# A change to a kernel

A Trainium2 kernel in raw Bass. Each change is traced through the code before it is run; then its result is given, and at the end why.

## The inputs

From the reference program:

~~~python
kernel_name = 'mk_perceiver_d2_seqx_r4_c8f04e'
~~~

The reference program's inputs, by name, type and shape:

~~~text
x: float32 [2, 256, 256]
ctx_1024: float32 [2, 4096, 256]
mask_1x1xSxS2_ik0: int32 [1, 1, 256, 4096]
L0_attn_W_DQ: float32 [256, 32]
L0_attn_b_DQ: float32 [32]
L0_attn_W_UQ: float32 [32, 1024]
L0_attn_b_UQ: float32 [1024]
L0_attn_W_DKV: float32 [256, 32]
L0_attn_b_DKV: float32 [32]
L0_attn_W_UK: float32 [32, 1024]
L0_attn_b_UK: float32 [1024]
L0_attn_W_UV: float32 [32, 1024]
L0_attn_b_UV: float32 [1024]
L0_attn_W_QR: float32 [32, 256]
L0_attn_b_QR: float32 [256]
L0_attn_W_KR: float32 [256, 32]
L0_attn_b_KR: float32 [32]
L0_attn_W_O: float32 [1024, 256]
L0_attn_b_O: float32 [256]
L0_ffn_gate_w: float32 [8, 256]
L0_ffn_we_gate: float32 [8, 256, 688]
L0_ffn_we_up: float32 [8, 256, 688]
L0_ffn_we_down: float32 [8, 688, 256]
L0_ffn_sw_gate: float32 [256, 688]
L0_ffn_sw_up: float32 [256, 688]
L0_ffn_sw_down: float32 [688, 256]
L1_xattn_w_out: float32 [256, 256]
L1_xattn_b_out: float32 [256]
L1_attn_Wq: float32 [256, 256]
L1_attn_bq: float32 [256]
L1_attn_Wk: float32 [256, 256]
L1_attn_bk: float32 [256]
L1_attn_Wv: float32 [256, 256]
L1_attn_bv: float32 [256]
L1_ffn_sim_matrix: float32 [256, 16]
L1_ffn_gates: float32 [16]
L1_ffn_q_proj: float32 [16, 256, 64]
L1_ffn_k_proj: float32 [16, 256, 64]
L1_ffn_v_proj: float32 [16, 256, 64]
L1_ffn_o_proj: float32 [16, 64, 256]
~~~

## The kernel

This version passes the check below. Parts that the changes do not touch are left out, as marked.

~~~python
from contextlib import ExitStack
import numpy as np
import concourse.bass as bass
from concourse import mybir
ALU = mybir.AluOpType
ACT = mybir.ActivationFunctionType
AX = mybir.AxisListType
F32 = mybir.dt.float32
BF16 = mybir.dt.bfloat16
I32 = mybir.dt.int32
P = 128
B, S, D = 2, 256, 256
T = B * S
TT = T // P
DC = D // P
CTX = 4096
QT = S // P
# ... lines 18 to 28 left out
E3, F3, TOP = 8, 688, 2
FT = (F3 + P - 1) // P
FLAST = F3 - (FT - 1) * P
MOST3 = T // P
BLOCKS3 = TOP * T // P + E3 - 1
# ... lines 34 to 39 stand in the diff
NEG_ROWS = slice(32, 34)
GROUPS = 8
# ... lines 42 to 44 left out
KT4 = CTX // P
RING = 4
MAXES = GROUPS
# ... lines 48 to 54 left out
Q_PARTS = (0, 1, None, 0, 2, None, 1, 0)
Q_TERMS = [[n for n, part in enumerate(Q_PARTS) if part == k] for k in range(3)]
SLAB_LOADS = 10
NF = D // 2 + 1
E6, HD6 = 16, 64
# ... lines 60 to 66 stand in the diff
LOGIT6, NORM6 = 320, 448
HEAD6, SCORE6, AV6, PT6, MIX6, OUT6 = (4, 5), (7, 6), (7, 6), ((4, 3), (5, 7)), ((3, 0), (0, 3)), ((2, 2), (7, 5))
# ... lines 69 to 77 left out
class Arena:
    def __init__(self, tensor, start, end):
        self.t, self.at, self.end = tensor, start, end
    def take(self, shape, dt=F32, parts=(0, P), at=None):
        if at is not None:
            self.at = at
        size = 2 if dt == BF16 else 4
        n = int(np.prod(shape)) * size
        n = (n + 3) // 4 * 4
        v = self.t[parts[0]:parts[1], self.at // 4:(self.at + n) // 4]
        self.at += n
        assert self.at <= self.end, (self.at, self.end)
        if dt != F32:
            v = v.bitcast(dt)
        if len(shape) == 1:
            return v
        names = "abcd"[:len(shape)]
        return v.rearrange(f"p ({' '.join(names)}) -> p {' '.join(names)}",
                           **dict(zip(names[1:], shape[1:])))
class Link:
    def __init__(self, eng, sem):
        self.eng, self.sem, self.base, self.k = eng, sem, 0, 0
# ... lines 100 to 109 left out
def build(nc, a, out):
    ctx = ExitStack()
    with ctx:
        def sb(name, shape, dt=F32):
            return ctx.enter_context(nc.sbuf_tensor(name, shape, dt))
        def sem(name):
            return ctx.enter_context(nc.semaphore(name))
# ... lines 117 to 119 left out
        y_dram = nc.dram_tensor("y_by_token", (TOP * T + BLOCKS3 * P, D), F32, kind="Internal").ap()
        ways_dram = nc.dram_tensor("ways_sorted", (BLOCKS3 * P, 2), I32, kind="Internal").ap()
        fold_dram = nc.dram_tensor("fold_kept", (P, 3 * DC * 2 * NF), F32, kind="Internal").ap()
        brow_dram = nc.dram_tensor("bias_kept", (1, 3 * 2 * NF), F32, kind="Internal").ap()
        ones_dram = nc.dram_tensor("ones_row", (1, CTX), BF16, kind="Internal").ap()
        bank = ctx.enter_context(nc.psum_tensor("bank", [P, 8, 512], F32))
        x = sb("x", [P, TT, D])
        xn = sb("xn", [P, TT, D])
        xnT = sb("xnT", [P, DC, T])
        ident = sb("ident", [P, P])
        identb = sb("identb", [P, P], BF16)
        ones = sb("ones", [P, P])
        tri = sb("tri", [P, P])
        causal = sb("causal", [P, P])
        rev = sb("rev", [P, 16])
        stats = sb("stats", [P, TT, 6])
        moments = sb("moments", [P, TT, 2])
        var_eps = sb("var_eps", [P, TT])
        rstd = sb("rstd", [P, TT])
# ... lines 139 to 146 left out
        small = sb("small", [P, 8])
        square6 = sb("square6", [P, TT + E6])
# ... lines 149 to 154 stand in the diff
        room3 = sb("room3", [P, BLOCKS3, E3])
        count3 = sb("count3", [P, 4, E3])
        base3 = sb("base3", [P, TT, E3])
        spread3 = sb("spread3", [P, TOP, TT, E3])
        slot3f = sb("slot3f", [P, TOP, TT])
        slot3 = sb("slot3", [P, TOP * TT], I32)
# ... lines 161 to 164 left out
        ways3 = sb("ways3", [P, BLOCKS3, 2], I32)
        no_way3 = sb("no_way3", [P, BLOCKS3, 2], I32)
        place3 = sb("place3", [P, TOP * TT + 3])
        onesb = sb("onesb", [P, CTX // P], BF16)
        total = 181504
        region = sb("region", [P, total // 4])
# ... lines 171 to 185 left out
        summer = sb("summer", [P, DH4 + 1])
        A1 = Arena(region, slot_at(5), slot_at(7))
# ... lines 188 to 199 left out
        A1 = Arena(region, fold_at, fold_at + 12 * H2 * DK)
        uT2 = [A1.take([T]) for s in range(2)]
        p2 = [A1.take([QT, S]) for s in range(RING2)]
        A1 = Arena(region, tail_at, total)
# ... lines 204 to 207 left out
        zeros = A1.take([D])
# ... lines 209 to 214 left out
        A1 = Arena(region, tail_at, total)
# ... lines 216 to 219 left out
        A1 = Arena(region, both, total)
        silu = [A1.take([T]) for s in range(2)]
        hid = [A1.take([T]) for s in range(2)]
        xb = [xn[:, s, :] for s in range(XRING)]
# ... lines 224 to 229 stand in the diff
        qT4 = A1.take([U4, S], BF16)
# ... lines 231 to 237 stand in the diff
        q_rest = A1.take([TT, D])
        A1 = Arena(region, at, total)
        prob4 = [A1.take([2, S]) for s in range(PROBS)]
        sums_at = S
        pv_sb = [A1.take([S + QT * (DH4 + 1)]) for s in range(2)]
        bo4 = A1.take([D])
        A1 = Arena(region, A1.at + 1024, total)
# ... lines 245 to 248 left out
        flat = xnT[:, :, :].rearrange("p c t -> p (c t)")
        qmax4 = [flat[:, s * P:(s + 1) * P].bitcast(BF16) for s in range(RING)]
        junk = [flat[:, RING * P:2 * RING * P].bitcast(BF16), A1.take([2 * CH], BF16)]
        o4 = xn[:, :, :].rearrange("p t d -> p (t d)").rearrange("p (q e) -> p q e", q=QT)
# ... lines 253 to 259 stand in the diff
        fold_made = A3.take([3, DC, 2 * NF])
        assert A3.at <= slot_at(2) + KT4 // 2 * D * 4
        A3 = Arena(region, slot_at(2), ctx0_end)
        idft = A3.take([DC, D])
        fold = A3.take([3, DC, 2 * NF])
        brow = A3.take([3, 2 * NF])
        spec = A3.take([3, TT, 2 * NF])
        A3 = Arena(region, slot_at(1), slot_at(2))
# ... lines 268 to 273 left out
        A3 = Arena(region, mask_at, shared_at)
# ... lines 275 to 277 left out
        A1 = Arena(region, qT4_end, ctx1_end)
# ... lines 279 to 281 left out
        A1 = Arena(region, ctx0_end, qT4_end)
# ... lines 283 to 289 left out
        A1 = Arena(region, shared_at, slot_at(1))
# ... lines 291 to 296 left out
        dve_link = sem("dve_link")
        setup, identb_ready = sem("setup"), sem("identb_ready")
        ln_var, ln_rstd, xn_ready, xnT_psum, xnT_ready = (
            sem("ln_var"), sem("ln_rstd"), sem("xn_ready"), sem("xnT_psum"), sem("xnT_ready"))
# ... lines 301 to 317 left out
        v_blank = sem("v_blank")
        logit3_psum, slab_ones, o4_unit = sem("logit3_psum"), sem("slab_ones"), sem("o4_unit")
        in_w3, in_experts = sem("in_w3"), sem("in_experts")
        logit3, exp3 = sem("logit3"), sem("exp3")
        rows_zeroed, mask_moved = sem("rows_zeroed"), sem("mask_moved")
# ... lines 323 to 329 stand in the diff
        gate_psum, up_psum, silu_ready, hid_ready = (
            sem("gate_psum"), sem("up_psum"), sem("silu_ready"), sem("hid_ready"))
        y3_psum, y3_added = sem("y3_psum"), sem("y3_added")
        in_ctx, in_wout = [sem(f"in_ctx{b}") for b in range(B)], sem("in_wout")
        q_rows_ready, qT_psum, qT_ready = sem("q_rows_ready"), sem("qT_psum"), sem("qT_ready")
        slab_loaded = [sem(f"slab_loaded{s}") for s in range(RING)]
# ... lines 336 to 343 left out
        in_w5, fold_psum, fold_ready = sem("in_w5"), sem("fold_psum"), sem("fold_ready")
        later_queries = sem("later_queries")
# ... lines 346 to 364 left out
        def q_term(b, n):
            return q_rows[:, b * QT:(b + 1) * QT, :, n * DH4:(n + 1) * DH4]
        @block.sync
        def _(sp):
# ... lines 369 to 411 left out
                            *(a[n][e] for n in ("L0_ffn_we_gate", "L0_ffn_we_up", "L0_ffn_we_down")))
            load_expert(shared3, in_w3, a["L0_ffn_sw_gate"], a["L0_ffn_sw_up"], a["L0_ffn_sw_down"])
# ... lines 414 to 419 stand in the diff
            sp.wait_ge(mask_ready, QT)
            sp.dma_start(mask_dram, maskN_made.rearrange("p q k -> p (q k)")).then_inc(mask_moved, 16)
# ... lines 422 to 430 left out
            def load_rows(i):
                sp.dma_start(xb[i % XRING], rows_dram[i * P:(i + 1) * P, :]).then_inc(xb_in[i % XRING], 16)
            def load_slab(s, u):
                for n, part in enumerate(K_PARTS):
                    if part is not None:
                        sp.dma_start(slab[s][n * DH4:(n + 1) * DH4, :],
                                     keys_dram[part, bass.ds(u * DH4, DH4), :]).then_inc(slab_loaded[s], 16)
            def load_max_queries(s, u):
                mine = qT4[:, bass.ds(u, 1), :].rearrange("p o q -> p (o q)")
                sp.dma_start(qmax4[s][0:4 * DH4, :], mine[0:4 * DH4, :]).then_inc(slab_loaded[s], 16)
                sp.dma_start(qmax4[s][4 * DH4:6 * DH4, :], mine[0:2 * DH4, :]).then_inc(slab_loaded[s], 16)
                sp.dma_start(qmax4[s][6 * DH4:7 * DH4, :], mine[0:DH4, :]).then_inc(slab_loaded[s], 16)
# ... lines 443 to 446 left out
            def load_mask(c):
                q, k = c // 2, c % 2 * (CTX // 2)
                o = q * CTX + k
                sp.dma_start(maskN[:, q, k:k + CTX // 2], mask_dram[:, o:o + CTX // 2]).then_inc(mask_moved, 16)
            sp.wait_ge(rows_sent, 16 * TOP * TT)
            for i in range(XRING):
                load_rows(i)
            sp.wait_ge(ways_moved, 16 * TOP * TT)
            sp.dma_start(ways3[:, :, :], ways_dram.rearrange("(j p) w -> p j w", p=P)).then_inc(rows_zeroed, 16)
            for i in range(BLOCKS3):
                if i + XRING < BLOCKS3:
                    sp.wait_ge(xbT_psum, i + 1)
# ... lines 459 to 465 stand in the diff
                    load_mask(i - 2 * MOST3)
                if i == 3 * MOST3:
                    for n, name in enumerate("kvq"):
                        sp.dma_start(w5[:, n, :, :], a["L1_attn_W" + name].rearrange("(c p) n -> p c n", p=P)).then_inc(in_w5, 16)
                        sp.dma_start(b5[:, n, :], a["L1_attn_b" + name].rearrange("(c p) -> p c", p=P),
# ... lines 471 to 495 stand in the diff
                    sp.wait_ge(score4, HALVES * RING * i + HALVES * (s + 1))
                    load_slab(s, RING * i + s + RING)
                    load_max_queries(s, RING * i + s + RING)
            sp.wait_ge(v_ready, H4)
            sp.dma_start(fold, fold_dram.rearrange("p (n c f) -> p n c f", n=3, c=DC)).then_inc(in_w5, 16)
            sp.dma_start(brow, brow_dram.rearrange("o (n f) -> o n f", n=3).broadcast_to([P, 3, 2 * NF])).then_inc(in_w5, 16)
            sp.dma_start(idft[:, 0, :], a["c_idft"][0:P, :]).then_inc(in_w5, 16)
            sp.dma_start(idft[1:P, 1, :], a["c_idft"][P + 1:D, :]).then_inc(in_w5, 16)
            sp.dma_start(idft[0:1, 1, :], a["c_idft"][D:D + 1, :]).then_inc(in_w5, 16)
# ... lines 505 to 513 left out
            sp.dma_start(wo6, a["L1_ffn_o_proj"].rearrange("e d n -> (e d) n").rearrange("(j p) n -> p j n", p=P))\
              .then_inc(in_w5, 16)
# ... lines 516 to 520 left out
        def _(pool):
            nc.gpsimd.memset(minus_half[:, :], -0.5).then_inc(setup, 1)
            nc.gpsimd.memset(half[:, :], 0.5).then_inc(setup, 1)
            nc.gpsimd.memset(ones[:, :], 1.0).then_inc(setup, 1)
            pool.wait_ge(setup, 3)
            nc.gpsimd.memset(zeros, 0.0).then_inc(setup, 1)
# ... lines 527 to 535 left out
            def inverse_root(n, t0=0, t1=TT):
                pool.wait_ge(ln_var, n + 1)
                nc.gpsimd.tensor_tensor(out=rstd[:, t0:t1], in0=var_eps[:, t0:t1], in1=minus_half[:, t0:t1], op=ALU.pow)\
                  .then_inc(ln_rstd, 1)
            inverse_root(0)
            with pool.Fori(0, B) as b:
                with pool.Fori(0, NCH // B // 2) as j:
                    for s in range(2):
                        pool.wait_ge(low_ready, b * (NCH // B) + 2 * j + s + 1)
                        for part in range(3):
                            pool.dma_start(
                                keys_dram[part, bass.ds(b * D, D), bass.ds((2 * j + s) * CH, CH)]
                                .rearrange("(c p) f -> p c f", p=P),
# ... lines 549 to 555 stand in the diff
                                        xn[:, k % TT, :], None).then_inc(rows_sent, 16)
            pool.wait_ge(slots_ready, 3)
# ... lines 558 to 570 stand in the diff
                nc.gpsimd.tensor_tensor(out=x[:, later, :], in0=x[:, later, :], in1=got3[:, c, later, :], op=ALU.add)\
# ... lines 572 to 591 stand in the diff
                  .then_inc(v_ready, 1)
            pool.wait_ge(v_ready, 2)
            for u in range(2, U4):
                b, o = u // H4, u % H4 * DH4
# ... lines 596 to 599 left out
                nc.gpsimd.tensor_copy(vaug[u % 2][:, :, 0:DH4], ctx_nat[b][:, :, o:o + DH4]).then_inc(v_ready, 1)
# ... lines 601 to 612 left out
        def _(act):
            def norm_out(n):
                act.wait_ge(xnT_psum, n + 1)
                nc.scalar.activation(xnT[:, :, :], bank[:, 0:2, :], ACT.Copy).then_inc(xnT_ready, 1)
# ... lines 617 to 668 left out
            def queries_out(h):
                act.wait_ge(u2_psum, h + 1)
                nc.scalar.activation(uT2[h % 2][0:COLS2, :], bank[0:COLS2, 3, :], ACT.Copy).then_inc(u2_ready, 1)
# ... lines 672 to 680 left out
            def mask_out(g):
                act.wait_ge(maskT_psum, g + 1)
                nc.scalar.activation(maskT[:, 4 * g:4 * g + 4, :].rearrange("p a b -> p (a b)"), bf16_bank(3),
                                     ACT.Copy).then_inc(maskT_ready, 1)
            def values_out(g):
                act.wait_ge(o2_psum, UNITS2 // 2 * (g + 1))
                nc.scalar.activation(oT2[:, g, :], bank[:, 5 if g == 0 else 2, :], ACT.Copy).then_inc(o2_ready, 1)
# ... lines 688 to 698 left out
                    values_out(0)
# ... lines 700 to 706 stand in the diff
                act.wait_ge(gate_psum, f + 1)
                nc.scalar.activation(silu[f % 2][0:m, :], bank[0:m, f % 2, :], ACT.Silu).then_inc(silu_ready, 1)
            for i in range(BLOCKS3):
# ... lines 710 to 714 left out
                turned = bank[:, 4:6, :].rearrange("p a b -> p (a b)")
# ... lines 716 to 747 stand in the diff
                    act.wait_ge(o4_unit, u - 2)
                nc.scalar.activation(pv_sb[s % 2], bank[:, 7, 0:S + QT * (DH4 + 1)], ACT.Copy).then_inc(pv_copied, 1)
            def o4T_out(b):
                act.wait_ge(o4T_psum, b + 1)
                nc.scalar.activation(o4T[:, :, b * S:(b + 1) * S], bank[:, T5[b], :].rearrange("p (c q) -> p c q", c=DC),
                                     ACT.Copy).then_inc(o4T_ready, 1)
            def batch_norm_out(n, b, o=T5[1]):
                act.wait_ge(xnT_psum, n + 1)
                nc.scalar.activation(xnT[:, :, b * S:(b + 1) * S], bank[:, o, :].rearrange("p (c q) -> p c q", c=DC),
                                     ACT.Copy).then_inc(xnT_ready, 1)
# ... lines 758 to 764 left out
            def softmax_numerators(s, u, first=False, last=False):
                for n in range(HALVES):
# ... lines 767 to 775 left out
                    nc.scalar.activation(prob4[n % PROBS].rearrange("p a b -> p (a b)"), bank[:, SCORE4[n], :],
                                         ACT.Exp, scale=SCALE4).then_inc(exp4_ready, 1)
# ... lines 778 to 852 left out
        def _(pe):
            mm = nc.tensor.matmul
            def spin(b, n):
                for _ in range(n):
                    mm(bank[:, b, 0:P], ident[:, :], ident[:, :], start=True, stop=True, skip_group_check=True)
# ... lines 858 to 1031 left out
            def down3(f):
                m = P if f < FT - 1 else FLAST
                pe.wait_ge(hid_ready, f + 1)
                for t in range(TT):
                    last = mm(bank[:, 4 + t // 2, (t % 2) * D:(t % 2 + 1) * D], hid[f % 2][0:m, t * P:(t + 1) * P],
                              shared3[2][0:m, f, :], start=(f == 0 and t % 2 == 0), stop=(f == FT - 1),
                              skip_group_check=True)
                if f == FT - 1:
                    last.then_inc(y3_psum, 1)
            def ranks():
                pe.wait_ge(chosen_ready, 1)
                pe.wait_ge(in_const, 16 * N_CONST)
                chosen = pick[:, 4, :, 0:E3]
                mm(bank[:, 6, 0:TT * E3], tri[:, :], chosen, start=True, stop=False, skip_group_check=True)
# ... lines 1046 to 1051 stand in the diff
            for f in range(FT):
                m = P if f < FT - 1 else FLAST
# ... lines 1054 to 1063 left out
            def rows_T(i):
                pe.wait_ge(xb_in[i % XRING], 16 * (i // XRING + 1))
# ... lines 1066 to 1091 left out
            def down_rows(i, owner):
                pe.wait_ge(hT_ready, i + 1)
                if i > 0:
                    pe.wait_ge(by_ready, i)
# ... lines 1096 to 1101 left out
                last.then_inc(y3_psum, 1)
            def fold_weights(n):
                for o in range(DC):
                    for c in range(DC):
# ... lines 1106 to 1116 stand in the diff
            owner = owner_of(0)
            rows_T(0)
            pe.wait_ge(in_experts, 64 * E3)
            for i in range(BLOCKS3):
                gate_up(i, owner)
                if i > 0:
                    down_rows(i - 1, before)
# ... lines 1124 to 1147 stand in the diff
                last.then_inc(qT_psum, 1)
            def max_pair(s, u, m):
                q, c = m % 2, 2 * (m // 2)
                b = 3 + 2 * (m % 2)
                k = u * MAXES + m
# ... lines 1153 to 1258 left out
            def batch_norm_T(rows, norms, o=T5[1]):
                pe.wait_ge(xn_ready, norms)
# ... lines 1261 to 1275 left out
            def last_unit(j, whole):
# ... lines 1277 to 1279 left out
                elif j == 2 and not whole:
                    batch_norm_T(xn5[0], 5, T5[0])
                elif j == 2:
                    pe.wait_ge(in_w5, 16 * N_W5[2])
                    pe.wait_ge(xnT_ready, 4)
                    spectra(0)
# ... lines 1286 to 1302 stand in the diff
            pe.wait_ge(qT_ready, 2 * TT)
# ... lines 1304 to 1309 stand in the diff
                    unit(s, RING * i + s, i + 1)
            for s in range(RING - 1):
                unit(s, U4 - RING + s, U4 // RING, False, RING - 1 - s)
# ... lines 1313 to 1317 left out
            sum_rows(RING - 1, U4 - 1).then_inc(oT_psum, 1)
            pe.wait_ge(sim_sq, 1)
            pe.wait_ge(spec_ready, 2)
            for c in range(DC):
                last = mm(bank[:, 3, NORM6:NORM6 + E6], ones[:, :], sim2[:, c, :], start=(c == 0), stop=(c == DC - 1),
                          skip_group_check=True)
# ... lines 1324 to 1483 left out
        def _(dve):
# ... lines 1485 to 1495 left out
            def layer_scale(n, ts, rows=None):
                dve.wait_ge(ln_rstd, n + 1)
                for t in ts:
                    to = xn[:, t, :] if rows is None else rows[:, t - ts[0], :]
                    last = v.tensor_scalar(to, x[:, t, :], moments[:, t, 0:1], rstd[:, t:t + 1],
                                           ALU.subtract, ALU.mult)
                last.then_inc(xn_ready, 1)
                dve.wait_ge(xn_ready, norms_by_dve(n))
# ... lines 1504 to 1530 left out
            v.tensor_copy(identb[:, :], ident[:, :]).then_inc(identb_ready, 1)
# ... lines 1532 to 1537 left out
            NK = TOP * TT
            v.tensor_scalar(place3[:, 0:NK], rev[:, 0:NK], -1.0, 16.0, ALU.mult, ALU.add)
            link(v.tensor_reduce(place3[:, NK:NK + 1], tri[:, :], AX.X, ALU.add))
            v.tensor_scalar(place3[:, NK + 1:NK + 2], place3[:, NK:NK + 1], -float(NK), float(TOP * T), ALU.mult, ALU.add)
            link(v.tensor_scalar(place3[:, NK + 2:NK + 3], place3[:, NK:NK + 1], float(BLOCKS3), float(TOP * T - BLOCKS3),
# ... lines 1543 to 1548 stand in the diff
                if 3 <= c < 11:
                    q, k = (c - 3) // 4, (c - 3) % 4 * 1024
                    last = v.tensor_scalar(maskN_made[:, q, k:k + 1024], mask_raw[:, q, k:k + 1024], 0.0, MASKED,
                                           ALU.is_equal, ALU.mult)
                    if k == 3 * 1024:
                        last.then_inc(mask_ready, 1)
            def turn1(b, i):
                for s in range(SLOTS1):
# ... lines 1557 to 1561 left out
                    v.tensor_tensor(rest[r], ctxT[r], split[r][:, 0, :, :], ALU.subtract).then_inc(rest_ready, 1)
# ... lines 1563 to 1568 left out
                xs = x[:, b * QT:(b + 1) * QT, :]
                v.tensor_tensor(xs, xs, bank[:, 4:6, 0:D], ALU.add).then_inc(x_added1, 1)
# ... lines 1571 to 1582 left out
            def max2(n):
                dve.wait_ge(score2, n + 1)
                v.tensor_reduce(sm2[n % RING2][:, 0, :], bank[:, SCORE2[n % 3], :].rearrange("p (q k) -> p q k", q=QT),
                                AX.X, ALU.max, negate=True).then_inc(nmax2, 1)
# ... lines 1587 to 1601 left out
            for t in range(0, TT, 2):
                dve.wait_ge(y2_psum, t + 2)
                xs = x[:, t:t + 2, :]
# ... lines 1605 to 1609 left out
            v.tensor_tensor(prob[:, :, 0:E3], logits, wide(red[:, 0, :], E3), ALU.subtract).then_inc(logit3, 1)
            def hidden(f):
                m = P if f < FT - 1 else FLAST
                dve.wait_ge(up_psum, f + 1)
                dve.wait_ge(silu_ready, f + 1)
# ... lines 1615 to 1621 stand in the diff
            link(v.tensor_tensor(pr, pr, wide(red[:, 1, :], E3), ALU.mult))
            _, last = top2(pr, E3, -4.0)
            last.then_inc(chosen_ready, 1)
# ... lines 1625 to 1656 left out
            v.tensor_tensor(way3[:, :, 1].bitcast(F32).rearrange("p (c t) -> p c t", c=TOP), wsel3[:, 0, :, :],
                            wsel3[:, 1, 1, :].unsqueeze(1).broadcast_to([P, TOP, TT]), ALU.mult).then_inc(slots_ready, 1)
            for f in range(2, FT):
                hidden(f)
            dve.wait_ge(y3_psum, 1)
# ... lines 1662 to 1666 left out
            def y_out(i):
                dve.wait_ge(y3_psum, i + 2)
                if i >= XRING:
                    dve.wait_ge(y_stored[i % XRING], 16 * (i // XRING))
# ... lines 1671 to 1677 stand in the diff
                    dve.wait_ge(silu_ready, FT + 2 * i + n + 1)
# ... lines 1679 to 1682 left out
                if i + 1 < BLOCKS3:
# ... lines 1684 to 1700 stand in the diff
                link(v.tensor_copy(term(seconds[0]), rest_q))
                link(v.tensor_tensor(term(thirds[0]), rest_q, term(seconds[0]), ALU.subtract))
                for ns in (firsts, seconds):
# ... lines 1704 to 1727 stand in the diff
                dve.wait_ge(max_psum, 2 * k + 2 - MAXES if not isinstance(k, int) or k >= MAXES else k + 1)
                v.memset(small[0:1, 4 + q:5 + q], 0.0)
                v.tensor_tensor_reduce(out=junk[q], in0=bank[:, 3 + 2 * q:5 + 2 * q, :].rearrange("p a b -> p (a b)"),
                                       in1=maskN[:, q, 2 * c * CH:2 * (c + 1) * CH], scale=1.0,
                                       scalar=-3.0e38, op0=ALU.add, op1=ALU.max, accum_out=cmax[s][:, q, c:c + 1])\
                 .then_inc(max_taken, 1)
            def negmax_parts(s, u):
                dve.wait_ge(max_taken, u * MAXES + MAXES)
# ... lines 1736 to 1743 left out
            def rows_out(s, u):
# ... lines 1745 to 1754 left out
                v.tensor_tensor(o4[:, :, bass.ds(u * DH4, DH4)], sums[:, :, 0:DH4],
                                orec.unsqueeze(2).broadcast_to([P, QT, DH4]), ALU.mult).then_inc(o4_unit, 1)
# ... lines 1757 to 1770 left out
                        take_max(s % 2, u + 2, m)
# ... lines 1772 to 1779 stand in the diff
            take_max(1, 1, 1)
            for s in range(RING):
                unit(s, s, s >= 2)
            with dve.Fori(1, U4 // RING - 1) as i:
                link.loop(i - 1, 3 * RING)
# ... lines 1785 to 1792 left out
            def add_psum(b, o):
                xs = x[:, b * QT:(b + 1) * QT, :]
# ... lines 1795 to 1804 left out
            def spectrum_out(k):
# ... lines 1806 to 1808 left out
                v.tensor_tensor(spec[:, n, rows(b), :], bank[:, o:o + 2, 0:2 * NF],
                                brow[:, n, :].unsqueeze(1).broadcast_to([P, QT, 2 * NF]), ALU.add).then_inc(spec_ready, 1)
# ... lines 1811 to 2082 left out
~~~

## The check

Each version is built for the chip and then run in the instruction-level simulator with its race detector on. The run must end, and the outputs must be finite and agree with the reference within bounds. A version can fail by a data race, a semaphore race, a deadlock, NaN or inf, wrong values, a read of memory that it has not written, or a refusal by the build. The simulator fills memory that was never written with NaN and refuses most reads of bytes that still belong to an earlier tile. The race detector takes semaphore waits and drains, with what follows from them, as order. Queue order serves between TensorE's matmuls and transposes, except in the row-tile case below; on another engine it does not order a compute instruction's write after an earlier compute instruction's read, whatever the distance. It also counts as data races, when nothing orders them, two engines on one PSUM bank and 32-partition quadrant, reads included; two matmuls from different row tiles of one tiling mode into one bank and quadrant; and two Pool instructions in which different Q7 cores both read or both write the same 16 partitions, the cores being counted from each operand's start partition. A wait on an engine's compute instruction covers its earlier compute instructions. Most reads of SBUF or PSUM bytes last written under another tensor's name are refused, padding included.

## Change 1, to the kernel above

~~~diff
--- before.py
+++ after.py
@@ -34,6 +34,8 @@
 FH = F3 // 2
 SLOT3 = 2 * DC * F3 + FT * D
 XRING = 2
+PLACE6 = 256
+LAST_STORES = [len(range(s, BLOCKS3 - 1, XRING)) for s in range(XRING)]
 H4, DH4 = 16, 16
 U4 = B * H4
 ONE_ROWS = slice(32, 48)
@@ -60,7 +62,7 @@
 QKV = 3 * HD6
 DEEP6 = (5, 6, 2, 0, 1)
 HALF6 = QT * E6 // 2
-T5, Y5, SUM5, BROW5 = (3, 4), (4, 7), (2, 0), 0
+T5, Y5, SUM5, BROW5 = (3, 4), (4, 7), (2, 0), 2
 FOLD5 = (0, 2, 4)
 SPEC5 = (5, 3, 5, 0, 5, 0)
 SPEC5_FREE = (0, 0, 1, 0, 3, 4)
@@ -149,6 +151,7 @@
         root6 = sb("root6", [P, TT + E6])
         half = sb("half", [P, TT + E6])
         woutT = sb("woutT", [P, DC, D])
+        hot_rows = xn[:, QT:TT, :].rearrange("p t d -> p (t d)").rearrange("p (t n) -> p t n", t=TT)
         before3 = sb("before3", [P, E3, E3])
         steps3 = sb("steps3", [P, E3])
         places3 = sb("places3", [P, BLOCKS3])
@@ -224,6 +227,7 @@
         yb = [xnT[:, :, :].rearrange("p c t -> p (c t)")[:, s * D:(s + 1) * D] for s in range(XRING)]
         A1 = Arena(region, shared_at, slot_at(1))
         slab = [A1.take([CTX], BF16) for s in range(RING)]
+        got3 = Arena(region, A1.at - 2 * CTX, A1.at).take([TOP, TT, D])
         A1 = Arena(region, slot_at(2), total)
         ctx_nat = [A1.take([KT4, D])]
         ctx0_end = A1.at
@@ -231,7 +235,6 @@
         qT4_end = A1.at
         ctx_nat.append(A1.take([KT4, D]))
         ctx1_end = A1.at
-        got3 = Arena(region, A1.at, total).take([TOP, TT, D])
         vaug = [A1.take([KT4, 32]) for s in range(2)]
         at = A1.at
         q_rows = A1.take([TT, H4, P], BF16)
@@ -253,7 +256,7 @@
         o4T = xnT[:, :, :]
         wout = sb("wout", [P, DC, D])
         A3 = Arena(region, slot_at(2), slot_at(3))
-        brow_made = A3.take([3, 2 * NF])
+        brow_made = A3.take([2 * NF], parts=(0, 3))
         w5 = A3.take([3, DC, D], at=slot_at(2))
         b5 = A3.take([3, DC])
         dft = A3.take([DC, 2 * NF])
@@ -323,7 +326,7 @@
         chosen_ready, rank_psum, slots_ready = sem("chosen_ready"), sem("rank_psum"), sem("slots_ready")
         rows_sent, y_stored = sem("rows_sent"), [sem(f"y_stored{s}") for s in range(XRING)]
         xb_in = [sem(f"xb_in{s}") for s in range(XRING)]
-        got = [sem(f"got{b}") for b in range(B)]
+        got = [sem(f"got{k}") for k in range(3)]
         ways_moved = sem("ways_moved")
         xbT_psum, xbT_ready, hT_psum, hT_ready, by_ready = (
             sem("xbT_psum"), sem("xbT_ready"), sem("hT_psum"), sem("hT_ready"), sem("by_ready"))
@@ -414,6 +417,8 @@
             sp.wait_ge(setup, 4)
             sp.dma_start(rows_dram.rearrange("(p j) d -> p j d", p=P),
                          zeros.unsqueeze(1).broadcast_to([P, BLOCKS3, D])).then_inc(rows_zeroed, 16)
+            sp.dma_start(y_dram[0:TOP * T].rearrange("(p j) d -> p j d", p=P),
+                         zeros.unsqueeze(1).broadcast_to([P, TOP * TT, D])).then_inc(rows_zeroed, 16)
             sp.wait_ge(setup, 9)
             sp.dma_start(ways_dram.rearrange("(p j) d -> p j d", p=P), no_way3[:, :, :]).then_inc(rows_zeroed, 16)
             sp.dma_start(ones_dram.rearrange("o (p f) -> p (o f)", p=P), onesb[:, :]).then_inc(rows_zeroed, 16)
@@ -459,7 +464,7 @@
                     load_rows(i + XRING)
                 if i in (MOST3, 2 * MOST3, 3 * MOST3):
                     sp.wait_ge(by_ready, i)
-                if MOST3 <= i < MOST3 + RING:
+                if MOST3 <= i < MOST3 + RING - 1:
                     load_slab(i - MOST3, i - MOST3)
                     sp.dma_start(slab[i - MOST3][ONE_ROWS, :], ones_dram.broadcast_to([DH4, CTX])).then_inc(slab_ones, 16)
                 if 2 * MOST3 <= i < 3 * MOST3:
@@ -471,25 +476,30 @@
                                      allow_slow_non_contiguous=True).then_inc(in_w5, 16)
                     sp.dma_start(dft, a["c_dft"].rearrange("(c p) n -> p c n", p=P)).then_inc(in_w5, 16)
             for s in range(XRING):
-                sp.wait_ge(y_stored[s], 16 * ((BLOCKS3 - s + XRING - 1) // XRING))
-            for b in range(B):
-                sp.dma_start(got3[:, :, b * QT:(b + 1) * QT, :],
-                             y_dram[0:TOP * T].rearrange("(p c t) d -> p c t d", c=TOP, t=TT)[:, :, b * QT:(b + 1) * QT, :])\
-                  .then_inc(got[b], 16)
+                sp.wait_ge(y_stored[s], 16 * LAST_STORES[s])
+            for k, (b, c) in enumerate(((0, 0), (0, 1), (1, 0), (1, 1))):
+                sp.dma_start(got3[:, c, b * QT:(b + 1) * QT, :],
+                             y_dram[0:TOP * T].rearrange("(p c t) d -> p c t d", c=TOP, t=TT)[:, c, b * QT:(b + 1) * QT, :])\
+                  .then_inc(got[min(k, 2)], 16)
+            sp.wait_ge(by_ready, BLOCKS3)
             for c in range(4, 8):
                 load_ctx(0, c)
+            sp.wait_ge(later_queries, 3)
+            sp.wait_ge(slab_ones, 16 * (RING - 1))
+            load_slab(RING - 1, RING - 1)
+            sp.dma_start(slab[RING - 1][ONE_ROWS, :], ones_dram.broadcast_to([DH4, CTX])).then_inc(slab_ones, 16)
             sp.wait_ge(fold_ready, 4)
             sp.dma_start(fold_dram, fold_made.rearrange("p n c f -> p (n c f)")).then_inc(in_w5, 16)
-            sp.dma_start(brow_dram, brow_made[0:1, :, :].rearrange("p n f -> p (n f)")).then_inc(in_w5, 16)
+            sp.dma_start(brow_dram.rearrange("o (n f) -> (o n) f", n=3), brow_made).then_inc(in_w5, 16)
             sp.wait_ge(in_w5, 16 * N_W5[1])
             for c in range(4):
                 load_ctx(0, c)
             sp.wait_ge(qT_ready, QT)
             for s in range(1, RING):
                 load_max_queries(s, s)
+            sp.wait_ge(qT_ready, 2 * TT)
             for c in range(8):
                 load_ctx(1, c)
-            sp.wait_ge(qT_ready, 2 * TT)
             sp.dma_start(bo4, a["L1_xattn_b_out"].partition_broadcast(P)).then_inc(in_wout, 16)
             with sp.Fori(0, U4 // RING - 1) as i:
                 for s in range(RING):
@@ -549,7 +559,7 @@
                                 split[s][:, part, :, :]).then_inc(stored[s], 16)
             inverse_root(1)
             inverse_root(2)
-            pool.wait_ge(rows_zeroed, 48)
+            pool.wait_ge(rows_zeroed, 64)
             pool.wait_ge(slots_ready, 1)
             for k in range(TOP * TT):
                 pool.indirect_dma_start(rows_dram, bass.IndirectOffsetOnAxis(ap=slot3[:, k:k + 1], axis=0),
@@ -558,13 +568,13 @@
             for k in range(TOP * TT):
                 pool.indirect_dma_start(ways_dram, bass.IndirectOffsetOnAxis(ap=slot3[:, k:k + 1], axis=0),
                                         way3[:, k, :], None).then_inc(ways_moved, 16)
-            pool.wait_ge(rows_zeroed, 64)
-            for i in range(BLOCKS3):
+            pool.wait_ge(rows_zeroed, 80)
+            for i in range(BLOCKS3 - 1):
                 pool.wait_ge(by_ready, i + 1)
                 pool.indirect_dma_start(y_dram, bass.IndirectOffsetOnAxis(ap=ways3[:, i, 0:1], axis=0),
                                         yb[i % XRING], None).then_inc(y_stored[i % XRING], 16)
             later = slice(QT, TT)
-            pool.wait_ge(got[1], 16)
+            pool.wait_ge(got[2], 32)
             for c in range(TOP):
                 if c:
                     pool.wait_ge(later_queries, c)
@@ -572,20 +582,15 @@
                   .then_inc(later_queries, 1)
             inverse_root(3, 0, QT)
             inverse_root(4, QT, TT)
-            pool.wait_ge(ln_rstd, 5)
-            for t in range(QT, TT):
-                last = nc.gpsimd.tensor_scalar(out=xn[:, t, :], in0=x[:, t, :], scalar1=moments[:, t, 0:1],
-                                               scalar2=rstd[:, t:t + 1], op0=ALU.subtract, op1=ALU.mult)
-            last.then_inc(later_queries, 1)
             later_xn = xn[:, later, :].rearrange("p t (h d) -> p t h d", d=DH4)
             later_rest = q_rest[:, later, :].rearrange("p t (h d) -> p t h d", d=DH4)
-            pool.wait_ge(later_queries, 4)
+            pool.wait_ge(later_queries, 5)
             nc.gpsimd.tensor_tensor(out=later_rest, in0=later_xn, in1=q_term(1, Q_TERMS[0][0]), op=ALU.subtract)\
               .then_inc(later_queries, 1)
-            pool.wait_ge(later_queries, 6)
+            pool.wait_ge(later_queries, 7)
             nc.gpsimd.tensor_tensor(out=q_term(1, Q_TERMS[2][0]), in0=later_rest, in1=q_term(1, Q_TERMS[1][0]), op=ALU.subtract)\
               .then_inc(later_queries, 1)
-            pool.wait_ge(v_blank, 1)
+            pool.wait_ge(v_blank, 2)
             pool.wait_ge(in_ctx[0], 128)
             for u in range(2):
                 nc.gpsimd.tensor_copy(vaug[u][:, :, 0:DH4], ctx_nat[0][:, :, u * DH4:(u + 1) * DH4])\
@@ -700,7 +705,7 @@
             values_out(1)
             norm_out(2)
             act.wait_ge(logit3, 1)
-            act.wait_ge(rows_zeroed, 48)
+            act.wait_ge(rows_zeroed, 64)
             nc.scalar.activation(prob[:, :, 0:E3], prob[:, :, 0:E3], ACT.Exp).then_inc(exp3, 1)
             for f in range(FT):
                 m = P if f < FT - 1 else FLAST
@@ -716,32 +721,53 @@
                 nc.scalar.activation(hT3[:, 0:FT - 1, :].rearrange("p f t -> p (f t)"), turned[:, 0:(FT - 1) * P], ACT.Copy)
                 nc.scalar.activation(hT3[0:FLAST, FT - 1, :], turned[0:FLAST, (FT - 1) * P:FT * P], ACT.Copy)\
                   .then_inc(hT_ready, 1)
+            act.wait_ge(y3_psum, BLOCKS3 + 1)
+            many = ones[:, :].unsqueeze(1)
+            for r in range(2):
+                nc.scalar.activation(vaug[r][:, :, DH4 + 1:32], many[:, :, 0:31 - DH4].broadcast_to([P, KT4, 31 - DH4]),
+                                     ACT.Copy, scale=0.0)
+                last = nc.scalar.activation(vaug[r][:, :, DH4:DH4 + 1], many[:, :, 0:1].broadcast_to([P, KT4, 1]), ACT.Copy)
+            last.then_inc(v_blank, 1)
+            for n, part in enumerate(Q_PARTS):
+                if part is None:
+                    nc.scalar.activation(q_rows[:, :, :, n * DH4:(n + 1) * DH4].rearrange("p t h d -> p (t h) d"),
+                                         many[:, :, 0:DH4].broadcast_to([P, TT * H4, DH4]), ACT.Copy, scale=0.0)
+            for r in range(XRING):
+                act.wait_ge(y_stored[r], 16 * LAST_STORES[r])
+            act.wait_ge(y3_psum, BLOCKS3 + 3)
+            nc.scalar.activation(flat[64:P, 0:RING * P].rearrange("p (r q) -> p r q", r=RING),
+                                 many[64:P, :, :].broadcast_to([64, RING, P]), ACT.Copy, scale=0.0)
             for n in range(3):
                 act.wait_ge(fold_psum, n + 1)
                 nc.scalar.activation(fold_made[:, n, :, :], bank[:, FOLD5[n]:FOLD5[n] + 2, 0:2 * NF], ACT.Copy)\
                   .then_inc(fold_ready, 1)
             act.wait_ge(fold_psum, 4)
-            nc.scalar.activation(brow_made, bank[:, BROW5:BROW5 + 3, 0:2 * NF], ACT.Copy).then_inc(fold_ready, 1)
+            nc.scalar.activation(brow_made, bank[0:3, BROW5, 0:2 * NF], ACT.Copy).then_inc(fold_ready, 1)
             later = slice(QT, TT)
-            act.wait_ge(later_queries, 3)
-            nc.scalar.activation(q_term(1, Q_TERMS[0][0]), xn[:, later, :].rearrange("p t (h d) -> p t h d", d=DH4), ACT.Copy)\
-              .then_inc(later_queries, 1)
-            act.wait_ge(later_queries, 5)
-            nc.scalar.activation(q_term(1, Q_TERMS[1][0]), q_rest[:, later, :].rearrange("p t (h d) -> p t h d", d=DH4), ACT.Copy)\
-              .then_inc(later_queries, 1)
-            for n in range(TT * 2):
-                if n == QT:
-                    act.wait_ge(later_queries, 7)
-                    for ns in Q_TERMS[0:2]:
-                        for k in ns[1:]:
-                            last = nc.scalar.activation(q_term(1, k), q_term(1, ns[0]), ACT.Copy)
-                    last.then_inc(later_queries, 1)
+            def queries_kept(n):
                 t, half_h = TILE4[n]
                 act.wait_ge(qT_psum, n + 1)
                 u0 = (t // QT) * H4 + half_h * 8
                 nc.scalar.activation(qT4[:, u0:u0 + 8, (t % QT) * P:(t % QT + 1) * P],
                                      bf16_bank(n % 2).rearrange("p (h q) -> p h q", h=8),
                                      ACT.Copy).then_inc(qT_ready, 1)
+            queries_kept(0)
+            queries_kept(1)
+            act.wait_ge(later_queries, 4)
+            nc.scalar.activation(q_term(1, Q_TERMS[0][0]), xn[:, later, :].rearrange("p t (h d) -> p t h d", d=DH4), ACT.Copy)\
+              .then_inc(later_queries, 1)
+            queries_kept(2)
+            queries_kept(3)
+            act.wait_ge(later_queries, 6)
+            nc.scalar.activation(q_term(1, Q_TERMS[1][0]), q_rest[:, later, :].rearrange("p t (h d) -> p t h d", d=DH4), ACT.Copy)\
+              .then_inc(later_queries, 1)
+            act.wait_ge(later_queries, 8)
+            for ns in Q_TERMS[0:2]:
+                for k in ns[1:]:
+                    last = nc.scalar.activation(q_term(1, k), q_term(1, ns[0]), ACT.Copy)
+            last.then_inc(later_queries, 1)
+            for n in range(2 * QT, 2 * TT):
+                queries_kept(n)
             def sums_out(s, u):
                 act.wait_ge(pv_psum, u + 1)
                 if not isinstance(u, int) or u >= 3:
@@ -1046,6 +1072,7 @@
                 for t in range(1, TT):
                     mm(bank[:, 6, t * E3:TT * E3], ones[:, :], chosen[:, 0:TT - t, :], start=False, stop=(t == TT - 1),
                        skip_group_check=True)
+                mm(bank[:, 6, PLACE6:PLACE6 + P], ones[:, :], tri[:, :], start=True, stop=True, skip_group_check=True)
                 mm(bank[:, 6, 64:64 + TT * E3], ones[:, :], chosen, start=True, stop=True, skip_group_check=True)\
                     .then_inc(rank_psum, 1)
             pe.wait_ge(in_w3, 64)
@@ -1106,11 +1133,15 @@
                         last = mm(bank[:, FOLD5[n] + o, 0:2 * NF], w5[:, n, c, o * P:(o + 1) * P], dft[:, c, :],
                                   start=(c == 0), stop=(c == DC - 1))
                 last.then_inc(fold_psum, 1)
-            def fold_bias(n):
+            def fold_bias():
                 for c in range(DC):
-                    last = mm(bank[:, BROW5 + n, 0:2 * NF], b5[:, n, c:c + 1].broadcast_to([P, P]), dft[:, c, :],
-                              start=(c == 0), stop=(c == DC - 1))
-                return last
+                    last = mm(bank[0:3, BROW5, 0:2 * NF], b5[:, :, c], dft[:, c, :], start=(c == 0), stop=(c == DC - 1))
+                last.then_inc(fold_psum, 1)
+            def last_rows(b):
+                for q in range(QT):
+                    last = mm(bank[:, 6 + b, q * D:(q + 1) * D], hot_rows[:, b * QT + q, :], yb[(BLOCKS3 - 1) % XRING],
+                              start=True, stop=True, skip_group_check=True)
+                last.then_inc(y3_psum, 1)
             pe.wait_ge(slots_ready, 2)
             def owner_of(i):
                 return pe.value_load(owner3[0:1, i:i + 1], min_val=i // MOST3, max_val=E3 - 1)
@@ -1124,24 +1155,27 @@
                 before = owner
                 if i + 1 < BLOCKS3:
                     owner = owner_of(i + 1)
+                    if i == 0:
+                        pe.wait_ge(chosen_ready, 2)
                     rows_T(i + 1)
                 hidden_T(i)
             down_rows(BLOCKS3 - 1, before)
+            pe.wait_ge(by_ready, BLOCKS3)
+            for b in range(B):
+                last_rows(b)
             pe.wait_ge(in_w5, 16 * N_W5[0])
             for n in range(3):
                 fold_weights(n)
             pe.wait_ge(fold_ready, 2)
-            for n in range(3):
-                last = fold_bias(n)
-            last.then_inc(fold_psum, 1)
-            pe.wait_ge(fold_ready, 4)
+            fold_bias()
             def queries_T(n):
                 if n >= 2:
                     pe.wait_ge(qT_ready, n - 1)
                 t, half_h = TILE4[n]
-                pe.wait_ge(q_rows_ready, 1)
-                if t >= QT:
-                    pe.wait_ge(later_queries, 8)
+                if t < QT:
+                    pe.wait_ge(q_rows_ready, t + 1)
+                else:
+                    pe.wait_ge(later_queries, 9)
                 for h in range(8):
                     last = nc.tensor.transpose(bf16_bank(n % 2)[:, h * P:(h + 1) * P],
                                                q_rows[:, t, half_h * 8 + h, :], identb[:, :])
@@ -1286,17 +1320,22 @@
                     spectra(1)
                 elif j == 3 and whole:
                     spectra(2)
-            pe.wait_ge(xn_ready, 4)
-            spin(6, 8)
-            for n in range(TT):
-                queries_T(n)
-            pe.wait_ge(qT_ready, QT)
-            pe.wait_ge(slab_ones, 16 * RING)
+            queries_T(0)
+            queries_T(1)
+            pe.wait_ge(slab_ones, 16 * (RING - 1))
             pe.wait_ge(slab_loaded[0], 16 * (SLAB_LOADS - 3))
+            pe.wait_ge(fold_ready, 4)
+            between4 = {1: 2, 2: 3, 5: 4, 6: 5}
             for m in range(MAXES):
+                pe.wait_ge(qT_ready, min(m + 1, QT))
                 max_pair(0, 0, m)
-                if m >= MAXES - TT:
-                    queries_T(m - MAXES + 2 * TT)
+                if m in between4:
+                    queries_T(between4[m])
+                else:
+                    spin(2, 2)
+            queries_T(6)
+            queries_T(7)
+            spin(2, 4)
             pe.wait_ge(slab_loaded[1], 16 * SLAB_LOADS)
             for m in range(AHEAD):
                 max_pair(1, 1, m)
@@ -1304,6 +1343,8 @@
             negmax_T(0)
             pe.wait_ge(v_blank, 2)
             for s in range(RING):
+                if s == 1:
+                    pe.wait_ge(slab_ones, 16 * RING)
                 unit(s, s, 1, s == 0)
             with pe.Fori(1, U4 // RING - 1) as i:
                 for s in range(RING):
@@ -1543,6 +1584,8 @@
                                  ALU.mult, ALU.add))
             v.tensor_scalar(no_way3[:, :, 0], places3[:, :], place3[:, NK + 2:NK + 3], None, ALU.add).then_inc(setup, 1)
             link(v.tensor_scalar(way3[:, :, 0], place3[:, 0:NK], place3[:, NK + 1:NK + 2], None, ALU.add))
+            v.tensor_reduce(summer[:, :], ident[:, :].rearrange("p (k d) -> p d k", k=4)[:, 0:DH4 + 1, :], AX.X, ALU.add)\
+             .then_inc(v_blank, 1)
             def mask_step(c):
                 if c == 3:
                     dve.wait_ge(in_mask, 16)
@@ -1615,7 +1658,7 @@
                 v.tensor_tensor(hid[f % 2][0:m, :], silu[f % 2][0:m, :], bank[0:m, 2 + f % 2, :], ALU.mult)\
                  .then_inc(hid_ready, 1)
             dve.wait_ge(exp3, 1)
-            dve.wait_ge(rows_zeroed, 48)
+            dve.wait_ge(rows_zeroed, 64)
             pr = prob[:, :, 0:E3]
             link(v.tensor_reduce(red[:, 0, :], pr, AX.X, ALU.add))
             link(v.reciprocal(red[:, 1, :], red[:, 0, :]))
@@ -1671,7 +1714,17 @@
                 v.tensor_scalar(yb[i % XRING], bank[:, 7, 0:D], ways3[:, i, 1:2].bitcast(F32), None, ALU.mult)\
                  .then_inc(by_ready, 1)
             rows_out(0)
-            dve.wait_ge(rows_zeroed, 64)
+            dve.wait_ge(rows_zeroed, 80)
+            token, eighths = place3[:, TOP * TT:TOP * TT + 1], place3[:, 0:TOP * TT]
+            link(v.tensor_copy(token, ways3[:, BLOCKS3 - 1, 0:1]))
+            link(v.tensor_scalar(eighths, rev[:, 16 - TOP * TT:16], token, 1.0 / (TOP * TT), ALU.add, ALU.mult))
+            numbers = bank[:, 6, PLACE6:PLACE6 + P]
+            for t in range(TT):
+                link(v.tensor_scalar(hot_rows[:, t, :], numbers, eighths[:, t:t + 1], None, ALU.is_equal))
+            for t in range(TT):
+                last = v.scalar_tensor_tensor(hot_rows[:, t, :], numbers, eighths[:, TT + t:TT + t + 1], hot_rows[:, t, :],
+                                              ALU.is_equal, ALU.add)
+            last.then_inc(chosen_ready, 1)
             for i in range(BLOCKS3):
                 for n in range(2):
                     dve.wait_ge(up_psum, FT + 2 * i + n + 1)
@@ -1684,17 +1737,11 @@
                     rows_out(i + 1)
             y_out(BLOCKS3 - 1)
             dve.wait_ge(y3_added, 1)
-            def add_rows(b):
-                dve.wait_ge(got[b], 16)
-                xs = x[:, b * QT:(b + 1) * QT, :]
-                for c in range(TOP):
-                    link(v.tensor_tensor(xs, xs, got3[:, c, b * QT:(b + 1) * QT, :], ALU.add))
-            def split_queries(b):
-                ts = slice(b * QT, (b + 1) * QT)
-                xq = xn[:, ts, :].rearrange("p t (h d) -> p t h d", d=DH4)
-                rest_q = q_rest[:, ts, :].rearrange("p t (h d) -> p t h d", d=DH4)
+            def split_queries(t):
+                xq = xn[:, t, :].rearrange("p (h d) -> p h d", d=DH4)
+                rest_q = q_rest[:, t, :].rearrange("p (h d) -> p h d", d=DH4)
                 def term(n):
-                    return q_term(b, n)
+                    return q_rows[:, t, :, n * DH4:(n + 1) * DH4]
                 firsts, seconds, thirds = Q_TERMS
                 link(v.tensor_copy(term(firsts[0]), xq))
                 link(v.tensor_tensor(rest_q, xq, term(firsts[0]), ALU.subtract))
@@ -1704,24 +1751,29 @@
                     for n in ns[1:]:
                         last = v.tensor_copy(term(n), term(ns[0]))
                 last.then_inc(q_rows_ready, 1)
-            for n, part in enumerate(Q_PARTS):
-                if part is None:
-                    v.memset(q_rows[:, :, :, n * DH4:(n + 1) * DH4], 0.0)
             halves = [range(b * QT, (b + 1) * QT) for b in range(B)]
-            add_rows(0)
+            sooner, later = x[:, 0:QT, :], x[:, QT:TT, :]
+            for c in range(TOP):
+                dve.wait_ge(got[c], 16)
+                link(v.tensor_tensor(sooner, sooner, got3[:, c, 0:QT, :], ALU.add))
+            dve.wait_ge(y3_psum, BLOCKS3 + 2)
+            link(v.tensor_tensor(sooner, sooner, bank[:, 6, :].rearrange("p (q d) -> p q d", q=QT), ALU.add))
             layer_stats(halves[0])
-            link(v.memset(flat[64:P, 0:RING * P], 0.0))
             dve.wait_ge(later_queries, 2)
+            dve.wait_ge(y3_psum, BLOCKS3 + 3)
+            v.tensor_tensor(later, later, bank[:, 7, :].rearrange("p (q d) -> p q d", q=QT), ALU.add)\
+             .then_inc(later_queries, 1)
+            dve.wait_ge(later_queries, 3)
+            layer_scale(3, halves[0])
+            for t in range(QT):
+                split_queries(t)
             layer_stats(halves[1])
-            layer_scale(3, halves[0])
-            split_queries(0)
-            def values_blank():
-                for s in range(2):
-                    v.memset(vaug[s][:, :, DH4 + 1:32], 0.0)
-                    last = v.memset(vaug[s][:, :, DH4:DH4 + 1], 1.0)
-                last.then_inc(v_blank, 1)
-                v.tensor_reduce(summer[:, :], ident[:, :].rearrange("p (k d) -> p d k", k=4)[:, 0:DH4 + 1, :], AX.X, ALU.add)\
-                 .then_inc(v_blank, 1)
+            def later_scale():
+                dve.wait_ge(ln_rstd, 5)
+                for t in range(QT, TT):
+                    last = v.tensor_scalar(xn[:, t, :], x[:, t, :], moments[:, t, 0:1], rstd[:, t:t + 1],
+                                           ALU.subtract, ALU.mult)
+                last.then_inc(later_queries, 1)
             def take_max(s, u, m):
                 k = u * MAXES + m
                 q, c = m % 2, m // 2
@@ -1772,8 +1824,8 @@
             dve.wait_ge(mask_moved, 16 + 64)
             for m in range(MAXES):
                 take_max(0, 0, m)
-                if m == 3:
-                    values_blank()
+                if m == 0:
+                    later_scale()
             negmax_parts(0, 0)
             negmax_row(0)
             take_max(1, 1, 0)
~~~

### Trace

1. The hunks, in order.
- Constants: `PLACE6 = 256`; `LAST_STORES` counts stores of blocks 0..13 (BLOCKS3 = 2*4+8-1 = 15); `BROW5` moves from banks 0-2 to bank 2.
- `hot_rows` views xn[:, 2:4] as [4, 128]; `got3` moves onto slab[3]; `brow_made` becomes [3, 258]; `got` has three semaphores.
- SP: y_dram is zeroed, `rows_zeroed` thresholds rise by 16; got loads split in four; slab[3] loads late; `qT_ready` 8 moves before `load_ctx(1, c)`.
- Pool: 14 stores instead of 15; scaling of the later half leaves; `later_queries` renumbered.
- ACT: takes over the blanks of vaug, q_rows and flat; query copies reordered.
- PE: column-count matmul into bank 6, `fold_bias` with M=3, `last_rows` into banks 6 and 7, queries interleaved with `max_pair`.
- DVE: `summer` early, one-hot build, `split_queries` per tile, `later_scale` after the first `take_max`.

2. Zeroing counts. The increments are rows, y_dram, no_way and ones (64), then ways3 (80). ways3 is issued after `sp.wait_ge(rows_sent, 16 * TOP * TT)`, and those sends come after the Pool wait on 64, so 80 cannot be reached early. The changed ACT and DVE waits at 64 still cover the zeros row before its bytes are reused. Other uses of `rows_zeroed`, if any, are left out.

3. Does the one-hot give the right tokens? `place3 = 16 - rev` is used as 0..7, so rev is 16..1 and `rev[:, 8:16]` is 8..1. `way3` needs 8p + place, so 1024 - 8*rowsum = 8p, so tri's row sum is 128-p, and the column sum of tri is m+1. The test is (token + 8 - j)/8 == m+1, that is token = 8m+j. Layout "(p c t)" gives j = 4c+t, and the two loops use `eighths[:, t]` and `eighths[:, TT + t]`. Unused slots hold at least 1024, giving at least 128.125, above 128: no match. Division by 8 is exact. Values are right.

4. `numbers` is bank 6, columns 256..383. The new matmul with start=True clears bits only, and the rank group at 0..31 has finished its t=3 step by then, so nothing still accumulates. Could `rows_T(0)` collide with the DVE reads? Its body is left out. `rows_out(0)` stands on DVE before the reads, and PE waits `chosen_ready` 2 before `rows_T(1)`; the printed order fits a transposed block in columns 0..255. Spins write only 0:P of a bank. No printed line disturbs 256..383 before the DVE reads.

5. hot_rows bytes: could they still be read by an indirect send? DVE waits `rows_zeroed` 80, whose ways3 load follows `rows_sent`. xb uses xn[:, 0:2], disjoint. The writes are linked before the in-place second pass; `scalar_tensor_tensor` has one PSUM input and one SBUF tensor, legal by the Trainium skill's PSUM page. place3[0:9] is overwritten after linked readers. `later_scale` rewrites xn[:, 2:4] after DVE's wait on `y3_psum` 18, so after PE's last read.

6. Stores. `LAST_STORES` = [7, 7]: blocks 0,2..12 and 1,3..13. `y_out(14)` waits y_stored[0] >= 112 = 7 stores, met. Tokens of block 14 find zero in y_dram and get their share from PE. The zero writes precede the stores through 80.

7. `last_rows`: PE waits `by_ready` 15, so bank 7 is evacuated and yb[0] is written. Each q is a single full-K matmul of 256 columns, 512 in all per bank. `y3_psum` runs 1, then 16 after block 14, 17, 18; DVE waits 17 for bank 6 and 18 for bank 7. Meanwhile PE's folds touch banks 0-5. `max_pair` m=1 reaches bank 6 only after `q_rows_ready`, later on DVE. No bank conflict.

8. got3: 2*4*256*4 = 8192 bytes = 2*CTX, exactly slab[3]. Expert 0's weights there are dead by block 4 (min owner i//4). The four loads raise got[0], got[1] by 16 and got[2] by 32; waits match. The slab[3] load waits `later_queries` 3, raised by DVE after its own got3 reads and after Pool's 2. `slab_ones` is 48 before the fourth copy; PE waits 64 at s == 1. DVE's `take_max(s % 2, u + 2, m)` places unit 3's maxima no earlier than unit 1, so that is in time.

9. ACT blanks. `y3_psum` 16 follows all expert reads on PE. vaug and q_rows blanks precede `fold_ready` on ACT, and PE waits `fold_ready` 2 before any `queries_T`. flat[64:P, 0:512] covers yb; ACT waits both y_stored totals and `y3_psum` 18, so the store DMAs and PE's read are done. qmax4 loads wait `qT_ready`, raised later on ACT. Shapes: 15 columns each side for 17..31; [64, 4, 128] for flat. Source `ones` is written by Pool at the start. `scale=0.0` gives 0*1, since ACTIVATE computes func(scale*in+bias).

10. v_blank: DVE raises 1 early with `summer` (ident already copied to identb), ACT raises the second; Pool and PE now both wait 2. Only one combination meets it.

11. Fold bias: lhsT `b5[:, :, c]` is [128, 3], output bank[0:3, 2, 0:258], row n being bias n. Bank 2 was read by ACT for fold 1, covered by `fold_ready` 2. brow_made overlaps w5, but ACT waits `fold_psum` 4, after w5's reads. The DRAM row is written n-major and read n-major. `spin(2, ...)` follows PE's wait on `fold_ready` 4, as does `max_pair` on banks 3-5.

12. later_queries: Pool 1, 2; DVE 3; DVE 4 in `later_scale`; ACT 5; Pool 6; ACT 7; Pool 8; ACT 9. Each link waits on the one before it. Is there a cycle? DVE's 4 needs `take_max(0,0,0)`, so PE's m=0, needing `qT_ready` 1 and slab 0: ACT's `queries_kept(0)` and early loads. It also needs `ln_rstd` 5 from Pool, whose `ln_var` 5 comes from `layer_stats(halves[1])`, earlier on DVE. ACT then gives 5, and `queries_kept(2)`, (3) need PE's transposes at m=1 and m=2; m=2 may need max_taken from DVE's m=0, done. Then 6, 7, 8, 9, and PE asks for 9 only at m=5 with `queries_T(4)`.

13. That step holds if TILE4[0..3] have t < QT; its table is left out. If TILE4[2] were a later tile, PE would wait 9 while ACT waits in `queries_kept(2)`: a cycle. SP's `qT_ready` QT before the batch-0 maximum queries shows the first two are tiles 0 and 1 of half 0. The old PE placed four transposes before its maxima and four in m >= 4, which suits first half, then later half, but the table itself is unseen.

14. `split_queries(t)` raises `q_rows_ready` twice and PE waits t+1. The None columns are disjoint from the DVE terms. Pool's read of later_xn at 5 follows DVE's 4 through ACT. SP's moved `qT_ready` 8 feeds nothing ACT, PE, Pool or DVE needs to reach 8: Pool's wait on in_ctx[0] is served earlier.

15. No fault follows from the printed lines. The riskiest access is `numbers` in bank 6 beside the row transposes, closed by `rows_out(0)` before and `pe.wait_ge(chosen_ready, 2)` after; the riskiest wait is the interleave with TILE4, which closes only with the expected table. The forecast is a pass, with a hang as the chief alternative.

Verdict before the run: it passes the check (chance of passing: 77 in 100).

### Result

The version passed the check.

## Why change 1 passed

A near version failed with a data race:

~~~text
RaceCondition: Single-core race (core 0)
WRITE(region) without proper synchronization with prior op READ(region) which is DVE instruction #297, but this WRITE is only synchronized with DVE instructions through #296. The current op is SDMA packets on HWDGE queue of SP (qSPDynamicHW) engines 0,1,2,3,4,5,6,7,8,9,10,11,12,13,14,15 (#134 on engine 0).
Prior Instruction I-7943 : DVE TensorTensor wait:S[got0]>=16 out=[dt.float32@x_set:[[1024, 128], [1, 512]]] in=[dt.float32@x_set:[[1024, 128], [1, 512]], dt.float32@region_set+10240:[[45376, 128], [1, 512]]] op=AluOpType.add  update:S[dve_link]++1
[cut]
~~~

From that version to this one:

~~~diff
--- before.py
+++ after.py
@@ -485,5 +485,5 @@
             for c in range(4, 8):
                 load_ctx(0, c)
-            sp.wait_ge(later_queries, 2)
+            sp.wait_ge(later_queries, 3)
             sp.wait_ge(slab_ones, 16 * (RING - 1))
             load_slab(RING - 1, RING - 1)
~~~

`got3` now lies on the bytes of `slab[3]`, and two engines read it. DVE adds rows 0 to 1 in `for c in range(TOP)`. Pool adds rows 2 to 3 in `x[:, later, :]`. SP then refills those bytes with `load_slab(RING - 1, RING - 1)` and the ones rows, so the refill must follow both engines.

The line that keeps it right is `sp.wait_ge(later_queries, 3)`. Pool raises 1 and 2 with its own adds. DVE raises 3 with the add into `later`, which stands after both DVE reads of `got3` and after `dve.wait_ge(later_queries, 2)`. The check states that a wait on an engine's compute instruction covers its earlier compute instructions, so 3 covers all four reads.

The near version waited for 2, which only Pool's adds raise. Those adds wait on the got3 loads, not on DVE's adds. Its message names the pair's read as DVE #297, the TensorTensor waiting `S[got0]>=16` (the c = 0 add), while the SP write was ordered after DVE only through #296. The write is an SP DMA into `region`, likely the `slab[3]` refill; the cut message does not name the line. The deciding rule is the check's, that semaphore waits and what follows from them count as order, and the message applies it.

The trace in hindsight. Step 8 decided it: it found 8192 bytes shared by `got3` and `slab[3]`, and closed the refill with `later_queries` 3, "raised by DVE after its own got3 reads and after Pool's 2". The near run confirms that 2 would not do. Step 13 rested on the unprinted `TILE4`, step 4 on the unprinted `rows_T` body, and step 8's expert 0 placement on unprinted addresses. The pass shows no hang over `TILE4` and no reported bank 6 conflict in the simulator; it settles nothing about the chip. Step 15 ranked the bank 6 read above the `slab[3]` refill, the place the near run broke.

To carry over. When a buffer read by two engines is moved onto memory that a DMA later refills, check that the semaphore value the DMA waits for is raised after the last reads of both engines, not of one.
